# A change to a kernel

A Trainium2 kernel in raw Bass. Each change is traced through the code before it is run; then its result is given, and at the end why.

## The inputs

From the reference program:

~~~python
kernel_name = 'mk_seq_postln_d1_jaxref_r4_1a40e1'
_drawn_inputs = setup_inputs
def setup_inputs(seed: int=0):
    np.random.seed(seed)
    _w = jnp.asarray
    def _L0_attn_setup():
        import jax, jax.numpy as jnp
        import numpy as np
        import math
        B, N, E, D = (4, 2048, 256, 64)
        key = jax.random.key(seed)
        kx, kq, kk, kv, ko = jax.random.split(key, 5)
        x = jax.random.normal(kx, (B, N, E), dtype=jnp.float32)
        wq = jnp.sign(jax.random.normal(kq, (D, E), dtype=jnp.float32)) / math.sqrt(E)
        wk = jnp.sign(jax.random.normal(kk, (D, E), dtype=jnp.float32)) / math.sqrt(E)
        wv = jnp.sign(jax.random.normal(kv, (D, E), dtype=jnp.float32)) / math.sqrt(E)
        wo = jnp.sign(jax.random.normal(ko, (E, D), dtype=jnp.float32)) / math.sqrt(D)
        return {'x': x, 'wq': wq, 'wk': wk, 'wv': wv, 'wo': wo}
    _L0_attn_in = _L0_attn_setup()
    def _L0_ffn_setup():
        import jax, jax.numpy as jnp
        import numpy as np
        D_IN, D_HID = (256, 1024)
        def _ternary(key, shape):
            return jax.random.randint(key, shape, -1, 2).astype(jnp.float32)
        def _tlin(x, w, s):
            return jnp.einsum('bsi,oi->bso', x, w) * s
        key = jax.random.key(seed)
        ks = jax.random.split(key, 12)
        inv = lambda fan: 1.0 / np.sqrt(fan).astype(np.float32)
        return {'x': jax.random.normal(ks[0], (4, 512, D_IN), dtype=jnp.float32), 'w1_w': _ternary(ks[1], (D_HID, D_IN)), 'w1_s': jax.random.uniform(ks[2], (D_HID,), dtype=jnp.float32) * inv(D_IN), 'w2_w': _ternary(ks[3], (D_HID, D_IN)), 'w2_s': jax.random.uniform(ks[4], (D_HID,), dtype=jnp.float32) * inv(D_IN), 'h1_w': _ternary(ks[5], (D_HID, D_HID)), 'h1_s': jax.random.uniform(ks[6], (D_HID,), dtype=jnp.float32) * inv(D_HID), 'h2_w': _ternary(ks[7], (D_HID, D_HID)), 'h2_s': jax.random.uniform(ks[8], (D_HID,), dtype=jnp.float32) * inv(D_HID), 'w3_w': _ternary(ks[9], (D_IN, D_HID)), 'w3_s': jax.random.uniform(ks[10], (D_IN,), dtype=jnp.float32) * inv(D_HID)}
    _L0_ffn_in = _L0_ffn_setup()
    _d = {'L0_attn_x': _L0_attn_in['x'], 'L0_attn_wq': _L0_attn_in['wq'], 'L0_attn_wk': _L0_attn_in['wk'], 'L0_attn_wv': _L0_attn_in['wv'], 'L0_attn_wo': _L0_attn_in['wo'], 'L0_ffn_w1_w': _L0_ffn_in['w1_w'], 'L0_ffn_w1_s': _L0_ffn_in['w1_s'], 'L0_ffn_w2_w': _L0_ffn_in['w2_w'], 'L0_ffn_w2_s': _L0_ffn_in['w2_s'], 'L0_ffn_h1_w': _L0_ffn_in['h1_w'], 'L0_ffn_h1_s': _L0_ffn_in['h1_s'], 'L0_ffn_h2_w': _L0_ffn_in['h2_w'], 'L0_ffn_h2_s': _L0_ffn_in['h2_s'], 'L0_ffn_w3_w': _L0_ffn_in['w3_w'], 'L0_ffn_w3_s': _L0_ffn_in['w3_s']}
    _x0 = _d['L0_attn_x']
    _d['L0_attn_x'] = jax.random.normal(jax.random.fold_in(jax.random.key(seed), 1), (1, 4096, 256), dtype=_x0.dtype)
    del _x0
    return _d
def setup_inputs(seed=0):
    import zlib
    import numpy as np
    out = dict(_drawn_inputs(seed))
    spreads = {}
    factors = {'L0_ffn_w1_w': 8.0,
     'L0_ffn_w1_s': 8.0,
     'L0_ffn_w2_w': 8.0,
     'L0_ffn_w2_s': 8.0,
     'L0_ffn_h1_w': 8.0,
     'L0_ffn_h1_s': 8.0,
     'L0_ffn_h2_w': 8.0,
     'L0_ffn_h2_s': 8.0,
     'L0_ffn_w3_w': 8.0,
     'L0_ffn_w3_s': 8.0}
    for name, (base, spread) in spreads.items():
        noise = np.random.default_rng([zlib.crc32(name.encode()), seed]).standard_normal(out[name].shape)
        drawn = base * np.exp(spread * noise) if base else spread * noise
        out[name] = jnp.asarray(drawn.astype(out[name].dtype))
    for name, factor in factors.items():
        out[name] = (out[name] * factor).astype(out[name].dtype)
    return out
~~~

## The kernel

This version passes the check below. Parts that the changes do not touch are left out, as marked.

~~~python
import math
import concourse.bass as bass
from concourse import mybir
from contextlib import ExitStack
P = 128
TOK, E, D, HID = 4096, 256, 64, 1024
BLK = 512
NB = TOK // BLK
NP = NB // 2
TPB = BLK // P
EC = E // P
HC = HID // P
# ... lines 13 to 15 left out
CTX_SCALE = math.sqrt(3.0 / D)
NCST = 2
WCH = 1024
W1_AT, W2_AT = 0, EC * HID
NPROD = 7
USES = 18
# ... lines 22 to 27 stand in the diff
def n_bits(what, i):
    upto = BIT_ORDER.index((what, i)) + 1
    return sum(2 if kind == "sums" else 1 for kind, _ in BIT_ORDER[:upto])
# ... lines 31 to 36 stand in the diff
KV_BANK = (0, 1, 3, 0, 1, 3, 0, 1)
WARM_MIDDLE = 5
def quarters(p):
    return (0, 1, 2, 3, 4, 5) if p % 2 == 0 else (1, 0, 3, 2, 5, 4)
def homes(p, l):
    a, b, c, d, e, f = quarters(p)
    return (a, b, c, d, e, f) if l == 0 else (f, e, b, a, c, d)
def slot_of(p, u):
    return (u - 2 if p == NP - 1 and u >= 16 else u) % SLOTS
# ... lines 46 to 51 left out
def build(nc, xT_in, xr_in, wkv_src, wq_in, wo_in, w1_in, w2_in, h1_in, h2_in, w3_src, sc_in, s3_in, out):
# ... lines 53 to 55 left out
    with ctx:
        def sem(name):
            return ctx.enter_context(nc.semaphore(name))
# ... lines 59 to 70 left out
        w3 = sb("w3", [P, HC, E], f32r)
# ... lines 72 to 77 left out
        R = [sb(f"R{i}", [P, 2, KH, BLK], f32r) for i in range(SLOTS)]
        xr_at = top[0]
        xr = sb("xr", [P, 4, TPB * E])
        x1T_at = top[0]
        x1T = [sb(f"x1T{i}", [P, 2, EC, BLK], f32r) for i in range(2)]
        qs = [sb(f"qs{i}", [P, BLK], f32r) for i in range(2)]
# ... lines 84 to 86 left out
        T1s = sb("T1s", [2 * D, 2, E], f32r)
        beside5_at = top[0]
        s3b = sb("s3b", [P, E])
        sb("beside5_rest", [P, BLK - E])
        sc = sb("sc", [P, 4, HC])
        ident = sb("ident", [P, P])
        ones = sb("ones", [P, 1])
        nhalf = sb("nhalf", [P, TPB])
        eps = sb("eps", [P, TPB])
        nones = sb("nones", [P, TPB])
        shift = sb("shift", [P, 2, TPB])
        st = [sb(f"st{i}", [P, 2, TPB, 6]) for i in range(2)]
        mv = [sb(f"mv{i}", [P, 2, TPB, 2]) for i in range(2)]
        ve = [sb(f"ve{i}", [P, 2, TPB]) for i in range(2)]
        rstd = [sb(f"rstd{i}", [P, 2, TPB]) for i in range(2)]
# ... lines 102 to 124 left out
        ps = ctx.enter_context(nc.psum_tensor("ps", [P, 8, BLK], f32))
        A, B = 0, 4
# ... lines 127 to 132 left out
        xT_here = [sem(f"xT_in{f}") for f in range(NB)]
        q_raw, q_stored = sem("q_raw"), sem("q_stored")
        wq_rounded, xhi_done, xlo_done = sem("wq_rounded"), sem("xhi_done"), sem("xlo_done")
        xf_in = [sem(f"xf_in{i}") for i in range(4)]
# ... lines 137 to 151 left out
        q_ready, qhi_done, qlo_done = sem("q_ready"), sem("qhi_done"), sem("qlo_done")
        op_tile, op_ready, tr_ready = sem("op_tile"), sem("op_ready"), sem("tr_ready")
# ... lines 154 to 166 left out
        last_norm = [sem(f"last_norm{i}") for i in range(2)]
        tile_scaled = sem("tile_scaled")
        tile_sum = [sem(f"tile_sum{i}") for i in range(2)]
        tile_stats = [sem(f"tile_stats{i}") for i in range(2)]
        tile_aggr = [sem(f"tile_aggr{i}") for i in range(2)]
        tile_ve = [sem(f"tile_ve{i}") for i in range(2)]
        tile_rstd = [sem(f"tile_rstd{i}") for i in range(2)]
# ... lines 174 to 192 left out
        def xf_rows(b):
            return 16 if b < 4 else 48
        UNIT_STORED = 32
        def rows_bank(b):
            if b < NB - 2:
                return A + 2 * (b % 2)
            return B + 2 * (b % 2)
# ... lines 200 to 205 stand in the diff
            return x.rearrange("p (t c n) -> p c t n", c=EC, t=TPB)
# ... lines 207 to 213 stand in the diff
        def _(sp):
            sources = (h1_in, h2_in)
            def load_xT(f):
                sp.dma_start(xT[f][:, :], xT_in[:, f * TPB * E:(f + 1) * TPB * E]).then_inc(xT_here[f], 16)
            def store_q(b):
                sp.wait_ge(q_raw, b - 1)
                sp.dma_start(q_dram[:, b - 4, :], q_stage[b - 4][:, :]).then_inc(q_stored, 16)
            def load_q(b):
                sp.wait_ge(q_stored, 16 * (NB - 4))
                sp.dma_start(xr[:, b % 4, 0:BLK], q_dram[:, b - 4, :]).then_inc(xf_in[b % 4], 16)
            def load_rows(b):
                sp.dma_start(xr[:, b % 4, :], xr_in[:, b * TPB * E:(b + 1) * TPB * E]).then_inc(xf_in[b % 4], 16)
            def load_rows_late(b):
                sp.wait_ge(qlo_done, b + 1)
# ... lines 228 to 260 left out
            def store_block(b):
                if b == NB - 2:
# ... lines 263 to 265 left out
                sp.dma_start(out[:, b * TPB * E:(b + 1) * TPB * E], xr[:, b % 4, :]).then_inc(stored[b % 2], 16)
            sp.dma_start(xT[0][:, 0:E], xT_in[:, 0:E]).then_inc(x_first, 16)
            sp.dma_start(xT[0][:, E:TPB * E], xT_in[:, E:TPB * E]).then_inc(xT_here[0], 16)
            load_xT(1)
            for f in range(2, NB):
# ... lines 271 to 324 left out
            for p in range(1, NP):
# ... lines 326 to 338 left out
                if p < NP - 1:
                    for b in (2 * p + 2, 2 * p + 3):
                        sp.wait_ge(qlo_done, b + 1)
# ... lines 342 to 344 left out
            store_block(NB - 2)
            for q in range(TPB):
                sp.wait_ge(*((tile_norm[1], q + 1) if q < TPB - 1 else (last_norm[1], 1)))
                at = (NB - 1) * TPB * E + q * E
                sp.dma_start(out[:, at:at + E], xr[:, 3, q * E:(q + 1) * E]).then_inc(stored[1], 16)
# ... lines 350 to 352 left out
        def _(pool):
            nc.gpsimd.memset(ident[:, :], 0.0).then_inc(made, 1)
            pool.wait_ge(made, 1)
            nc.gpsimd.affine_select(out=ident[:, :], in_=ident[:, :], compare_op=ALU.not_equal, fill=1.0, base=0,
                                    pattern=[[-1, P]], channel_multiplier=1).then_inc(made, 1)
            nc.gpsimd.memset(ones[:, :], 1.0).then_inc(made, 1)
            nc.gpsimd.memset(nhalf[:, :], -0.5).then_inc(made, 1)
            nc.gpsimd.memset(eps[:, :], EPS).then_inc(made, 1)
# ... lines 361 to 363 left out
            def combine_first(i):
                w11, w21, _, w22 = (unit[i][:, a, :] for a in range(4))
                pool.wait_ge(unit_in[i], 16)
                pool.wait_ge(bits_done, n_bits("whole", i))
                if i >= 6:
                    pool.wait_ge(h_made, 2 * HC)
                nc.gpsimd.tensor_tensor(beside[i][:, :], w11, w21, ALU.subtract).then_inc(combo_step, 1)
                pool.wait_ge(combo_step, 3 * i + 1)
                nc.gpsimd.tensor_tensor(w21, w21, w22, ALU.add).then_inc(combo_step, 1)
            def combine_second(i):
                w11, w21, w12_, _ = (unit[i][:, a, :] for a in range(4))
                pool.wait_ge(combo_step, 3 * i + 2)
                nc.gpsimd.tensor_tensor(w11, w21, w11, ALU.subtract).then_inc(combo_step, 1)
                pool.wait_ge(combo_step, 3 * i + 3)
                nc.gpsimd.tensor_tensor(w12_, w12_, w11, ALU.subtract).then_inc(combos_made, 1)
            def combine(i):
                combine_first(i)
                combine_second(i)
            def inverse_deviation(ln, n):
                k = (n - ln) % 2
                pool.wait_ge(aggr_done[ln], n)
                nc.gpsimd.tensor_tensor(ve[ln][:, k, :], mv[ln][:, k, :, 1], eps[:, :], ALU.add).then_inc(ve_done[ln], 1)
                pool.wait_ge(ve_done[ln], n)
                nc.gpsimd.tensor_tensor(rstd[ln][:, k, :], ve[ln][:, k, :], nhalf[:, :], ALU.pow).then_inc(rstd_done[ln], 1)
            def lo_of_last(c):
# ... lines 389 to 391 left out
                nc.gpsimd.tensor_tensor(r[:, 1, c, :], quarter[operand_home(p, u)][:, c, :], r[:, 0, c, :].bitcast(f32),
                                        ALU.subtract).then_inc(lo_tail, 1)
            def shift_of_block():
                pool.wait_ge(tile_norm[0], ACT_TILES[0])
                nc.gpsimd.tensor_tensor(shift[:, 0, :], mv[1][:, 0, :, 0], nones[:, :], ALU.mult).then_inc(shift_half, 1)
                pool.wait_ge(shift_half, 1)
                pool.wait_ge(rstd_done[1], NB - 1)
                nc.gpsimd.tensor_tensor(shift[:, 0, :], shift[:, 0, :], rstd[1][:, 0, :], ALU.mult).then_inc(shift_done, 1)
            def shift_of_tile(ln, q):
                pool.wait_ge(tile_rstd[ln], q + 1)
# ... lines 402 to 414 stand in the diff
                else:
                    pool.wait_ge(gelu_done, n_gelu(2 * p, (0, 1, 3, 2)[which], c))
            def differences(p, l):
                L = 2 * p + l
                x11, _, x12, x22, t2 = (quarter[i] for i in homes(p, l)[:5])
                for c in range(KH):
                    quarter_made(p, l, 0, c)
                    quarter_made(p, l, 2, c)
                    nc.gpsimd.tensor_tensor(x12[:, c, :], x12[:, c, :], x11[:, c, :], ALU.subtract).then_inc(t_done, 1)
# ... lines 424 to 427 left out
                    elif p > 0:
# ... lines 429 to 432 left out
                    nc.gpsimd.tensor_tensor(t2[:, c, :], x22[:, c, :], x12[:, c, :], ALU.subtract).then_inc(t_done, 1)
            def further_differences(p, l):
                L, u0 = 2 * p + l, NPROD * l
                x11, x21, _, _, t2 = (quarter[i] for i in homes(p, l)[:5])
                for c in range(KH):
                    pool.wait_ge(lo_done, n_split(p, u0, c))
                    pool.wait_ge(t_done, n_t(L, 2 * c + 1))
                    nc.gpsimd.tensor_tensor(x11[:, c, :], t2[:, c, :], x11[:, c, :], ALU.subtract).then_inc(t_done, 1)
                for c in range(KH):
                    pool.wait_ge(lo_done, n_split(p, u0 + 1, c))
# ... lines 443 to 453 stand in the diff
                differences(p, 0)
                if p > 0:
                    inverse_deviation(1, 2 * p)
                further_differences(p, 0)
                if p == 0:
                    for i in range(KH + 1, NU):
                        combine(i)
# ... lines 461 to 472 left out
        def _(act):
# ... lines 474 to 483 left out
            def copy_kvt(f):
                act.wait_ge(kvt_ready, f - 1)
                nc.scalar.copy(kvT[f % 2][:, :], ps[:, KV_BANK[f], :]).then_inc(kvt_out, 1)
# ... lines 487 to 498 left out
            def bits_of_whole(i):
                act.wait_ge(unit_in[i], 16)
                bits(unit[i][:, 0:3:2, :].bitcast(u16).rearrange("p a (n two) -> p a n two", two=2)[:, :, :, 0], 1 + i // KH, i % KH)
# ... lines 502 to 510 left out
            def raw_q(b):
                act.wait_ge(q_ready, b + 1)
                nc.scalar.copy(xr[:, b, 0:BLK] if b < 4 else q_stage[b - 4][:, :], ps[:, Q_BANK[b], :]).then_inc(q_raw, 1)
            def hi_of_q(b):
                if b < 2:
                    act.wait_ge(q_ready, b + 1)
                elif b == 2:
                    act.wait_ge(op_tile, TPB)
                else:
                    act.wait_ge(op_ready, max(b - 2, 1))
                if b in (2, 3):
                    act.wait_ge(q_raw, b - 1)
                elif b >= 4:
                    act.wait_ge(xf_in[b % 4], Q_HERE)
                nc.scalar.copy(qs[b % 2][:, :], ps[:, Q_BANK[b], :] if b < 2 else xr[:, b % 4, 0:BLK]).then_inc(qhi_done, 1)
            def hi_of_transposed(b, bank):
                act.wait_ge(tr_ready, b + 1)
                if b in (2, 3):
                    act.wait_ge(unit_out[b + 4], UNIT_STORED)
                for c in range(EC):
                    nc.scalar.copy(x1T[b % 2][:, 0, c, :], ps[:, bank + c, :]).then_inc(trhi_done, 1)
# ... lines 532 to 538 stand in the diff
                    act.wait_ge(h_made, HC * beta + j - 1)
                if beta == 2 and j == 0:
                    act.wait_ge(unit_out[6], UNIT_STORED)
                    act.wait_ge(unit_out[7], UNIT_STORED)
                nc.scalar.activation(sg[:, j % 2, :], ps[:, base + (2 * j) % 4, :], ACT.Silu, scale=sc[:, 0, j:j + 1]).then_inc(silu_done, 1)
            def slot_free(p, u):
# ... lines 545 to 552 left out
                elif u < 2 * NPROD:
                    act.wait_ge(prod, n_prod(2 * p + u // NPROD, u % NPROD, KH - 1))
                elif u < 16:
                    act.wait_ge(w3a, p + 1)
                elif u == 16:
# ... lines 558 to 560 left out
            def hi(p, u, c):
# ... lines 562 to 564 left out
                elif n in (2, 3, 4, 5):
                    act.wait_ge(t_done, n_t(L, t_of(n, c)))
                elif u < NPROD:
# ... lines 568 to 575 left out
            def copy_out(L, i, j):
# ... lines 577 to 579 left out
                elif L > 0:
# ... lines 581 to 588 left out
                nc.scalar.copy(U[:, 1 if i == 2 else 0, j, :], ps[:, B + j, :]).then_inc(cp_done, 1)
            def gelu(p, l, i, j):
# ... lines 591 to 593 left out
                if i == 0:
# ... lines 595 to 598 left out
                    elif p > 0:
# ... lines 600 to 616 left out
                nc.scalar.activation(quarter[dst][:, j, :], src, ACT.Gelu, scale=sc[:, 2 + l, chunk:chunk + 1]).then_inc(gelu_done, 1)
            def hidden(p, l):
# ... lines 619 to 639 left out
                for j in range(KH):
                    copy_out(L, 2, j)
                    hi(p, u0 + 5, j)
                    if L == 0 and j == 1:
                        bits_of_whole(7)
                if more:
                    for i in range(2):
# ... lines 647 to 650 left out
                        else:
                            hi_of_transposed(2 * p + 2 + i, A + 2 * i)
# ... lines 653 to 670 left out
                for j in range(KH):
# ... lines 672 to 674 left out
                    elif not more:
# ... lines 676 to 679 left out
            nc.scalar.activation(rstd[1][:, 0, 0:1], ones[:, :], ACT.Silu)
# ... lines 681 to 697 left out
            raw_q(3)
            for f in range(5, NB):
                copy_kvt(f)
            bits_of_whole(0)
            raw_q(4)
            act.wait_ge(t1_ready, 1)
# ... lines 704 to 716 stand in the diff
                if j == 0:
                    bits_of_whole(2)
                if 2 <= j <= 3:
                    bits_of_sums(0, range(j - 2, j - 1))
                if j == TR1_AFTER:
                    hi_of_transposed(1, 6)
                if j >= KH:
                    hi(0, 0, j - KH)
                if j == 5:
                    bits_of_whole(3)
            for j in range(HC):
                silu(1, j, A)
                if j <= 1:
                    bits_of_sums(1, range(j, j + 1))
                if j == 2:
                    bits_of_whole(4)
# ... lines 733 to 735 left out
            nc.scalar.activation(rstd[1][:, 0, 0:1], ones[:, :], ACT.Gelu)
            for p in range(NP):
                hidden(p, 0)
                hidden(p, 1)
                if p < NP - 1:
                    beta = 2 * p + 2
                    for j in range(HC):
                        silu(beta, j, B)
                        hi(p, 15 + j // KH, j % KH)
                    for j in range(HC):
                        silu(beta + 1, j, B)
# ... lines 747 to 752 left out
            for q in range(TPB):
                normalise_tile(1, NB - 2, q, ACT_TILES[0] + 1, tail_norm)
            for q in range(TPB - 1):
                normalise_tile(1, NB - 1, q, ACT_TILES[0] + q + 2, tile_norm[1])
        @block.vector
        def _(dve):
            def flag_out(s):
                dve.wait_ge(flagsum, s + 1)
                nc.vector.tensor_reduce(fsum[:, s:s + 1], flag_at(s), AX.X, ALU.max).then_inc(fsum_done, 1)
                dve.wait_ge(fsum_done, s + 1)
                nc.vector.tensor_scalar(flag[:, s:s + 1], fsum[:, s:s + 1], 0.0, None, ALU.is_gt).then_inc(flag_done, 1)
            def lo_of_q(b):
                lower = slice(D, 2 * D)
                raw = ps[lower, Q_BANK[b], :] if b < 2 else xr[lower, b % 4, 0:BLK]
                dve.wait_ge(qhi_done, b + 1)
                nc.vector.tensor_tensor(qs[b % 2][lower, :], raw, qs[b % 2][lower, :].bitcast(f32), ALU.subtract).then_inc(qlo_done, 1)
            def low_x(f):
# ... lines 770 to 772 left out
                nc.vector.tensor_tensor(tiles_of(xlo[f]), tiles_of(xT[f]), xhi[f % 4].bitcast(f32).rearrange("p c (t n) -> p c t n", t=TPB),
                                        ALU.subtract).then_inc(xlo_done, 1)
            def lo_of_transposed(b, bank):
                for c in range(EC):
                    dve.wait_ge(trhi_done, b * EC + (c + 1))
                    nc.vector.tensor_tensor(x1T[b % 2][:, 1, c, :], ps[:, bank + c, :], x1T[b % 2][:, 0, c, :].bitcast(f32),
                                            ALU.subtract).then_inc(trlo_done, 1)
            def residual1(b, bank):
                dve.wait_ge(op_ready, b)
                dve.wait_ge(xf_in[b % 4], xf_rows(b))
                nc.vector.tensor_tensor(xr[:, b % 4, :], ps[:, bank:bank + 2, :].rearrange("p a n -> p (a n)"),
                                        xr[:, b % 4, :], ALU.add).then_inc(sum_done[0], 1)
            def residual2(b):
# ... lines 786 to 791 left out
                nc.vector.tensor_tensor(scaled, rows_of(b), s3b[:, :].unsqueeze(1).broadcast_to([P, TPB, E]),
                                        ALU.mult).then_inc(w3_used, 1)
                dve.wait_ge(w3_used, b + 1)
                nc.vector.tensor_tensor(xr[:, b % 4, :], scaled.rearrange("p t e -> p (t e)"), xr[:, b % 4, :],
                                        ALU.add).then_inc(sum_done[1], 1)
            def stats(ln, b, n, tiles=range(TPB)):
                y = xr[:, b % 4, :].rearrange("p (t e) -> p t e", e=E)
                dve.wait_ge(sum_done[ln], n)
                if n > 2:
                    dve.wait_ge(norm_done[ln], n - 2)
                elif b == 2:
                    dve.wait_ge(tile_norm[0], ACT_TILES[0])
                    dve.wait_ge(last_norm[0], TPB - ACT_TILES[0])
                for q in tiles:
                    last = nc.vector.bn_stats(st[ln][:, b % 2, q, :], y[:, q, :])
                if tiles[-1] < TPB - 1:
                    return
                last.then_inc(stats_done[ln], 1)
                dve.wait_ge(stats_done[ln], n)
                for q in range(TPB):
                    last = nc.vector.bn_aggr(mv[ln][:, b % 2, q, :], st[ln][:, b % 2, q, :])
                last.then_inc(aggr_done[ln], 1)
            def normalise(ln, b, n):
                y = xr[:, b % 4, :].rearrange("p (t e) -> p t e", e=E)
                dve.wait_ge(rstd_done[ln], n)
                for q in range(TPB):
                    last = nc.vector.tensor_scalar(y[:, q, :], y[:, q, :], mv[ln][:, b % 2, q, 0:1], rstd[ln][:, b % 2, q:q + 1],
                                                   ALU.subtract, ALU.mult)
                last.then_inc(norm_done[ln], 1)
            def gate(p, beta, j, base):
# ... lines 822 to 825 left out
                nc.vector.scalar_tensor_tensor(quarter[dst][:, j % KH, :], ps[:, base + (2 * j + 1) % 4, :], sc[:, 1, j:j + 1],
                                               sg[:, j % 2, :], ALU.mult, ALU.mult).then_inc(h_made, 1)
            def lo(p, u, c):
                r = R[slot_of(p, u)]
                dve.wait_ge(hi_done, n_split(p, u, c))
                nc.vector.tensor_tensor(r[:, 1, c, :], quarter[operand_home(p, u)][:, c, :], r[:, 0, c, :].bitcast(f32),
                                        ALU.subtract).then_inc(lo_done, 1)
# ... lines 833 to 838 left out
            def add_first(L, j):
                dve.wait_ge(cp_done, n_copy(L, 0, j))
                dve.wait_ge(prod, n_prod(L, 1, j))
                nc.vector.tensor_tensor(U[:, 0, j, :], ps[:, A + j, :], U[:, 0, j, :], ALU.add).then_inc(add_done, 1)
            def add_fourth(L, j):
                dve.wait_ge(cp_done, n_copy(L, 2, j))
                dve.wait_ge(prod, n_prod(L, 5, j))
                nc.vector.tensor_tensor(U[:, 1, j, :], ps[:, A + j, :], U[:, 1, j, :], ALU.add).then_inc(add_done, 1)
            def add_third(L, j):
                dve.wait_ge(cp_done, n_copy(L, 1, j))
                dve.wait_ge(prod, n_prod(L, 6, j))
                nc.vector.tensor_tensor(U[:, 0, j, :], ps[:, A + j, :], U[:, 0, j, :], ALU.add).then_inc(add_done, 1)
            def hidden(p, l):
# ... lines 852 to 880 left out
                if more:
                    for i in range(2):
# ... lines 883 to 886 left out
                        else:
                            lo_of_transposed(a + i, A + 2 * i)
                for j in range(KH):
                    lo(p, u0 + 6, j)
                if L == 0:
                    flag_out(4)
                for j in range(KH + 1):
                    if j < KH:
                        add_fourth(L, j)
                    if L == 0 and j == KH - 1:
                        residual1(a, B)
                    if j > 0:
                        lo(p, u0 + 7, j - 1)
                if L == 0:
                    residual1(b, B + 2)
                if l == 0 and p > 0 and more:
                    residual1(a, B)
                    residual1(b, B + 2)
                if p == 0 and l == 1:
                    flag_out(6)
# ... lines 907 to 909 left out
                if l == 1 and not more:
                    residual2(NB - 2)
# ... lines 912 to 917 left out
                else:
                    for j in range(KH):
                        add_third(L, j)
                        if j < 2:
                            stats(1, NB - 2, NB - 1, (range(2), range(2, TPB))[j])
# ... lines 923 to 930 left out
            for f in range(NB):
# ... lines 932 to 934 left out
                nc.vector.tensor_copy(kv[f % 2][:, :], ps[:, KV_BANK[f], :]).then_inc(kv_out, 1)
                if f == 0:
                    low_x(0)
                    flag_out(0)
                elif f == 1:
# ... lines 940 to 944 left out
                elif f <= 4:
                    if f == 4:
                        lo_of_q(1)
                    low_x(f + 3)
            dve.wait_ge(et_ready, NB)
            nc.vector.tensor_copy(ET[:, :, :], ps[0:D, 2, 0:D].unsqueeze(1).broadcast_to([D, 2, D])).then_inc(et_out, 1)
            dve.wait_ge(t1_ready, 1)
# ... lines 952 to 981 stand in the diff
            for j in range(HC):
                gate(0, 0, j, A)
                if j == 0:
                    stats(0, 1, 1)
                if j == 2:
# ... lines 987 to 991 left out
            for j in range(HC):
                if j == KH:
                    dve.wait_ge(q_stored, 16 * (NB - 4))
                gate(0, 1, j, A)
                if j == 0:
                    lo(0, 0, KH - 1)
                if j == 5:
                    flag_out(2)
                if j % 2 == 1:
                    both_parts(j // 2)
            for p in range(NP):
                hidden(p, 0)
                hidden(p, 1)
                if p < NP - 1:
                    beta = 2 * p + 2
                    for j in range(HC):
                        gate(p + 1, beta, j, B)
# ... lines 1009 to 1012 left out
                    for j in range(HC):
                        gate(p + 1, beta + 1, j, B)
                        if j < KH:
                            lo(p, 17, j)
                        else:
# ... lines 1018 to 1024 stand in the diff
                for n in pieces:
                    b, part, c = n // 4, n // 2 % 2, n % 2
# ... lines 1027 to 1033 stand in the diff
                    last = nc.tensor.matmul(ps[:, Q_BANK[b], :], wqr[:, c, :] if view is exact else wq[:, c, :], view(x),
                                            start=part == 0 and c == 0, stop=part == 1 and c == 1)
                    if part == 1 and c == 1:
                        last.then_inc(q_ready, 1)
            def kv_products(f):
                if f == 0:
# ... lines 1040 to 1043 left out
                for q in range(TPB):
                    if f == 0 and q == 1:
                        pe.wait_ge(xT_here[0], 16)
                    for c in range(EC):
                        last = nc.tensor.matmul(ps[:, f % 2, q * P:(q + 1) * P], xt[:, q, c, :], wkv[:, c, :],
                                                start=c == 0, stop=c == EC - 1)
                last.then_inc(kv_ready, 1)
            def kv_transposed(f, view):
                if f > 2:
                    pe.wait_ge(kv_out, f - 2)
                for part in range(2):
                    pe.wait_ge(*((xhi_done, f + 1) if part == 0 else (xlo_done, n_xlo(f))))
                    for c in range(EC):
                        x = xhi[f % 4][:, c, :] if part == 0 else tiles_of(xlo[f])[:, c, :, :]
                        last = nc.tensor.matmul(ps[:, KV_BANK[f], :], wkvr[:, c, :] if view is exact else wkv[:, c, :], view(x),
                                                start=part == 0 and c == 0, stop=part == 1 and c == 1)
                last.then_inc(kvt_ready, 1)
            def kv_turned(f):
                pe.wait_ge(kvt_out, f - 1)
                for q in range(TPB):
                    last = nc.tensor.transpose(ps[:, KV_BANK[f], q * P:(q + 1) * P], kvT[f % 2][:, q * P:(q + 1) * P], ident[:, :])
                last.then_inc(kv_ready, 1)
            def energy(f):
                pe.wait_ge(kv_out, f + 1)
                for q in range(TPB):
                    k, v = kv[f % 2][:, q * P:q * P + D], kv[f % 2][:, q * P + D:(q + 1) * P]
                    last = nc.tensor.matmul(ps[0:D, 2, 0:D], v, k, start=(f == 0 and q == 0),
                                            stop=(f == NB - 1 and q == TPB - 1))
                last.then_inc(et_ready, 1)
# ... lines 1073 to 1084 stand in the diff
                    last = attention_tile(b, q, to(q))
                last.then_inc(op_ready, 1)
            def transposed_tile(b, q, bank):
                y = xr[:, b % 4, :].rearrange("p (t e) -> p t e", e=E)
                for c in range(EC):
                    last = nc.tensor.transpose(ps[:, bank + c, q * P:(q + 1) * P], y[:, q, c * P:(c + 1) * P], ident[:, :])
                return last
            def transposes(b, bank):
                pe.wait_ge(norm_done[0], b)
                for q in range(TPB):
                    last = transposed_tile(b, q, bank)
                last.then_inc(tr_ready, 1)
            def flag_sum(s):
                pe.wait_ge(bits_done, n_bits(*(("wq", 0), ("w12", 1), ("whole", KH - 1), ("sums", KH - 1), ("whole", NU - 1),
                                               ("sums", NU - 1), ("w3", 1))[s]))
                if s < FLAGS - 1:
                    row, col, n = ((0, BITS - 2, 2), (0, 0, 2), (1, 0, KH), (1, KH, 2 * KH), (2, 0, KH), (2, KH, 2 * KH))[s]
                    at = lowf[:, row, col:col + n]
                else:
                    at = lowf[:, :, :].rearrange("p s c -> p (s c)")
                nc.tensor.matmul(flag_at(s), ones[:, :], at, start=True, stop=True).then_inc(flagsum, 1)
# ... lines 1106 to 1124 left out
            def l1_free(beta, t):
                p = beta // 2
                if t >= 4:
                    u = t - 4
                    pe.wait_ge(silu_done if u % 2 == 0 else h_made, HC * beta + u // 2 + 1)
                elif beta % 2 == 1:
                    pe.wait_ge(silu_done if t % 2 == 0 else h_made, HC * (beta - 1) + HC - 1 + t // 2)
                elif beta > 0:
                    pe.wait_ge(gelu_done, n_gelu(2 * p - 1, 1, t))
                elif t == 3:
                    pe.wait_ge(q_raw, NB - 2)
            def l1(beta, base, view, side=None):
                for t in range(2 * HC):
                    j, at = t // 2, (W1_AT, W2_AT)[t % 2]
                    l1_free(beta, t)
                    if beta == 0 and t < 2:
                        pe.wait_ge(w12_in[t % 2], 16)
                    for n in range(2 * EC):
                        c, part = (n % EC, n // EC) if t == 0 else (n // 2, n % 2)
                        if t == 0:
                            pe.wait_ge((trhi_done, trlo_done)[part], beta * EC + (c + 1))
                        w = view(w12[:, at + c * HID + j * P:at + c * HID + (j + 1) * P])
                        last = nc.tensor.matmul(ps[:, base + t % 4, :], w, view(x1T[beta % 2][:, part, c, :]),
                                                start=n == 0, stop=n == 2 * EC - 1)
                    last.then_inc(l1_tile, 1)
                    if side is not None:
                        side(t)
            def bank_free(p, l, n, j):
                L = 2 * p + l
                if n == 0 and l == 0:
# ... lines 1155 to 1157 left out
                    elif j == 0:
                        pe.wait_ge(h_made, 2 * HC * (p + 1))
                elif n == 0:
# ... lines 1161 to 1163 left out
                elif n == 1 and l == 0:
# ... lines 1165 to 1169 left out
                elif n == 1:
                    pe.wait_ge(add_done, n_add(L - 1, 2, j))
                elif n in (2, 3, 4):
                    pe.wait_ge(cp_done, n_copy(L, n - 2, j))
                elif n == 5:
# ... lines 1175 to 1179 left out
            def product(p, l, n, view, side=None):
                L, u = 2 * p + l, NPROD * l + n
                g = NPROD * L + n
                bank = B if n in (0, 2, 3, 4) else A
                for j in range(KH):
                    if L == 0 and n == 0 and j == KH - 1:
                        pe.wait_ge(h_made, 2 * HC)
                        flag_sum(3)
                    if L == 1 and n == 1 and j == 0:
                        pe.wait_ge(add_done, n_add(0, 2, KH - 1))
                        flag_sum(5)
# ... lines 1191 to 1195 left out
                    for k in range(KH):
# ... lines 1197 to 1199 left out
                        for part in range(2):
                            last = nc.tensor.matmul(ps[:, bank + j, :], w, view(R[slot_of(p, u)][:, part, k, :]),
                                                    start=n in (0, 1, 5) and k == 0 and part == 0,
                                                    stop=n in (1, 4, 6) and k == KH - 1 and part == 1, skip_group_check=True)
                    last.then_inc(prod, 1)
# ... lines 1205 to 1245 left out
            def w3_half(b, half, view):
# ... lines 1247 to 1256 left out
                for k in range(KH):
                    pe.wait_ge(lo_done, n_split(p, u, k))
                    w = view(w3[:, at + k, :])
                    for q in range(TPB):
                        for part in range(2):
                            last = nc.tensor.matmul(rows_of(b)[:, q, :], view(slot[:, part, k, q * P:(q + 1) * P]), w,
                                                    start=first and k == 0 and part == 0 and q % 2 == 0,
                                                    stop=not first and k == KH - 1 and part == 1, skip_group_check=True)
                if u == 15:
                    last.then_inc(w3a, 1)
                if u == 16:
                    last.then_inc(w3c, 1)
                if u == 17:
                    last.then_inc(w3b, 1)
            def w3_last(view):
                p, L = NP - 1, 2 * NP - 1
                def tile(u, q, chunks=range(KH)):
# ... lines 1274 to 1277 left out
                    for k in chunks:
                        if q == 0:
                            pe.wait_ge(*((lo_tail, k + 1) if first else (lo_done, n_split(p, 16, k))))
                        for part in range(2):
                            last = nc.tensor.matmul(tail_rows(q), view(slot[:, part, k, q * P:(q + 1) * P]), view(w3[:, at + k, :]),
                                                    start=first and k == 0 and part == 0, stop=not first and k == KH - 1 and part == 1,
                                                    skip_group_check=True)
                    if not first and KH - 1 in chunks:
                        last.then_inc(w3b, 1)
# ... lines 1287 to 1297 left out
            keep_clock(WARM_START, 3)
# ... lines 1299 to 1301 left out
            flag_sum(0)
            kv_products(1)
            energy(0)
            def front(view):
                pe.wait_ge(wq_rounded, 1)
                pe.wait_ge(wkv_rounded, 1)
                q_pieces(range(4), view)
                for f in range(2, NB):
                    kv_transposed(f, view)
                    if f <= Q_BETWEEN:
                        q_pieces(range(4 * (f - 1), 4 * f), view)
# ... lines 1313 to 1318 left out
                kv_turned(NB - 1)
                energy(NB - 2)
                q_pieces(range(16, 18), view)
                energy(NB - 1)
                pe.wait_ge(cst_in, 16 * NCST)
                q_pieces(range(18, 20), view)
                pe.wait_ge(et_out, 1)
# ... lines 1326 to 1340 stand in the diff
                return transposed_tile(0, q, 6)
            def attention_half(h):
                pe.wait_ge(qlo_done, 2)
                pe.wait_ge(q_raw, 4 + h)
                for q in (2 * h, 2 * h + 1):
                    last = attention_tile(1, q, ps[:, 4 + h, q % 2 * E:(q % 2 + 1) * E])
                return last
            def first_l1(view):
                def side(t):
                    if t == 2 * TR1_AFTER + 1:
                        pe.wait_ge(trlo_done, EC)
                        transposes(1, 6)
                def flag_side(t):
                    if t == HC:
                        pe.wait_ge(trlo_done, 2 * EC)
                        flag_sum(2)
                for q in range(TPB):
                    last = transposed_first(q)
                last.then_inc(tr_ready, 1)
                attention_half(0)
                attention_half(1).then_inc(op_ready, 1)
                l1(0, A, view, side)
                l1(1, A, view, flag_side)
# ... lines 1364 to 1366 left out
            def rest(view):
                for p in range(NP):
# ... lines 1369 to 1371 left out
                    if p < NP - 1:
                        l1(2 * p + 2, B, view)
# ... lines 1374 to 1376 left out
                        l1(2 * p + 3, B, view)
# ... lines 1378 to 1384 left out
def kernel(**inputs):
# ... lines 1386 to 1390 left out
    x = get("attn_x").reshape(P, NB, TPB, E)
    arrays = {
        "xT": x.reshape(P, NB, TPB, EC, P).transpose(4, 1, 2, 3, 0).reshape(P, TOK * EC),
        "x_rows": x.reshape(P, NB * TPB * E),
# ... lines 1395 to 1401 left out
        "w3T": get("ffn_w3_w").T.reshape(HC, P, E).transpose(1, 0, 2).reshape(P, HC * E),
# ... lines 1403 to 1408 left out
    out = nc.dram_tensor("out", (P, NB * TPB * E), mybir.dt.float32, kind="ExternalOutput").ap()
# ... lines 1410 to 1412 left out
~~~

## The check

Each version is built for the chip and then run in the instruction-level simulator with its race detector on. The run must end, and the outputs must be finite and agree with the reference within bounds. A version can fail by a data race, a semaphore race, a deadlock, NaN or inf, wrong values, a read of memory that it has not written, or a refusal by the build. The simulator fills memory that was never written with NaN and refuses most reads of bytes that still belong to an earlier tile.

## Change 1, to the kernel above

~~~diff
--- before.py
+++ after.py
@@ -22,6 +22,7 @@
 SLOTS = 3
 NU = 2 * KH
 BITS = 3 * KH
+X_TILES = 3
 BIT_ORDER = [("wkv", 0), ("wq", 0), ("whole", 0), ("w12", 0), ("w12", 1), ("whole", 1), ("whole", 2), ("sums", 0), ("whole", 3),
              ("sums", 1), ("whole", 4), ("sums", 2), ("sums", 3), ("whole", 5), ("sums", 4),
              ("whole", 6), ("whole", 7), ("sums", 5), ("sums", 6), ("sums", 7), ("w3", 0), ("w3", 1)]
@@ -31,6 +32,7 @@
 WARM_START = 7
 TR1_AFTER = 4
 ACT_TILES = (1, 3)
+TILE_GROUPS = (((0, 1), (1, 2), (2, 4)), ((0, 1), (1, 2), (2, 3), (3, 4)))
 Q_BETWEEN = 4
 FLAGS = 7
 Q_BANK = (4, 5, 6, 7, 5, 4, 5, 3)
@@ -200,6 +202,8 @@
         def rows_of(b):
             at = rows_bank(b)
             return ps[:, at:at + 2, :].rearrange("p a n -> p (a n)").rearrange("p (t e) -> p t e", e=E)
+        def first_rows(q):
+            return ps[:, q, 0:E] if q < X_TILES else xr[:, 0, q * E:(q + 1) * E]
         def tail_rows(q):
             return ps[:, (B + 2, B + 3, A, A + 1)[q], 0:E]
         def tiles_of(x):
@@ -207,7 +211,7 @@
         def low_halves(ap):
             return ap.bitcast(u16).rearrange("p (n two) -> p n two", two=2)[:, :, 0]
         def flag_at(s):
-            bank = (A + 3, A, B + 3, A + 3, B + 3, A + 3, B)[s]
+            bank = (A + 3, B + 2, B + 3, A + 3, B + 3, A + 3, B)[s]
             return ps[0:1, bank, 0:(2, 2, KH, 2 * KH, KH, 2 * KH, 4 * BITS)[s]]
         block = ctx.enter_context(nc.Block())
         @block.sync
@@ -402,13 +406,13 @@
                 nc.gpsimd.tensor_scalar(shift[:, ln, q:q + 1], mv[ln][:, ln, q, 0:1], rstd[ln][:, ln, q:q + 1], -1.0,
                                         ALU.mult, ALU.mult).then_inc(shift_done, 1)
             def inverse_deviation_tilewise(ln):
-                for q in range(TPB):
-                    pool.wait_ge(tile_aggr[ln], q + 1)
-                    nc.gpsimd.tensor_tensor(ve[ln][:, ln, q:q + 1], mv[ln][:, ln, q, 1:2], eps[:, 0:1], ALU.add).then_inc(tile_ve[ln], 1)
-                    pool.wait_ge(tile_ve[ln], q + 1)
-                    nc.gpsimd.tensor_tensor(rstd[ln][:, ln, q:q + 1], ve[ln][:, ln, q:q + 1], nhalf[:, 0:1], ALU.pow).then_inc(tile_rstd[ln], 1)
-                    if q < ACT_TILES[ln]:
-                        shift_of_tile(ln, q)
+                for n, (a, z) in enumerate(TILE_GROUPS[ln]):
+                    pool.wait_ge(tile_aggr[ln], z)
+                    nc.gpsimd.tensor_tensor(ve[ln][:, ln, a:z], mv[ln][:, ln, a:z, 1], eps[:, a:z], ALU.add).then_inc(tile_ve[ln], 1)
+                    pool.wait_ge(tile_ve[ln], n + 1)
+                    nc.gpsimd.tensor_tensor(rstd[ln][:, ln, a:z], ve[ln][:, ln, a:z], nhalf[:, a:z], ALU.pow).then_inc(tile_rstd[ln], 1)
+                    if a < ACT_TILES[ln]:
+                        shift_of_tile(ln, a)
             def quarter_made(p, l, which, c):
                 if l == 0:
                     pool.wait_ge(h_made, HC * (2 * p + which // 2) + KH * (which % 2) + c + 1)
@@ -443,11 +447,11 @@
                     nc.gpsimd.tensor_tensor(x21[:, c, :], x21[:, c, :], t2[:, c, :], ALU.subtract).then_inc(t_done, 1)
             combine(0)
             inverse_deviation_tilewise(0)
-            combine(1)
-            combine_first(2)
+            combine_first(1)
             inverse_deviation(0, 1)
+            combine_second(1)
             pool.wait_ge(norm_done[0], 1)
-            combine_second(2)
+            combine(2)
             combine(3)
             combine(4)
             for p in range(NP):
@@ -532,7 +536,7 @@
             def normalise_tile(ln, b, q, n, done):
                 y = xr[:, b % 4, q * E:(q + 1) * E]
                 act.wait_ge(shift_done, n)
-                nc.scalar.activation(y, y, ACT.Identity, bias=shift[:, b % 2, q:q + 1], scale=rstd[ln][:, b % 2, q:q + 1]).then_inc(done, 1)
+                nc.scalar.activation(y, first_rows(q) if ln == 0 else y, ACT.Identity, bias=shift[:, b % 2, q:q + 1], scale=rstd[ln][:, b % 2, q:q + 1]).then_inc(done, 1)
             def silu(beta, j, base):
                 act.wait_ge(l1_tile, 2 * HC * beta + 2 * j + 1)
                 if beta > 0 or j >= 2:
@@ -704,13 +708,13 @@
             nc.scalar.activation(T1s[:, 0, :], ps[:, 3, 0:E], ACT.Copy, scale=CTX_SCALE).then_inc(t1_hi, 1)
             for i in range(2):
                 bits_of_w12(i)
-            bits_of_whole(1)
             for q in range(ACT_TILES[0]):
                 normalise_tile(0, 0, q, q + 1, tile_norm[0])
             raw_q(5)
             raw_q(6)
             hi_of_transposed(0, 6)
             raw_q(7)
+            bits_of_whole(1)
             act.wait_ge(cst_in, 16 * NCST)
             for j in range(HC):
                 silu(0, j, A)
@@ -952,30 +956,30 @@
             dve.wait_ge(t1_hi, 1)
             nc.vector.scalar_tensor_tensor(T1s[:, 1, :], ps[:, 3, 0:E], CTX_SCALE, T1s[:, 0, :].bitcast(f32),
                                            ALU.mult, ALU.subtract).then_inc(t1_lo, 1)
-            def normalised_tilewise(ln, b, add, between=None):
-                y = xr[:, b % 4, :].rearrange("p (t e) -> p t e", e=E)
-                for q in range(TPB):
-                    add(q, y[:, q, :]).then_inc(tile_sum[ln], 1)
-                    dve.wait_ge(tile_sum[ln], q + 1)
-                    nc.vector.bn_stats(st[ln][:, ln, q, :], y[:, q, :]).then_inc(tile_stats[ln], 1)
-                    dve.wait_ge(tile_stats[ln], q + 1)
-                    nc.vector.bn_aggr(mv[ln][:, ln, q, :], st[ln][:, ln, q, :]).then_inc(tile_aggr[ln], 1)
-                if between is not None:
-                    between()
-                for q in range(ACT_TILES[ln], TPB):
-                    dve.wait_ge(tile_rstd[ln], q + 1)
-                    nc.vector.tensor_scalar(y[:, q, :], y[:, q, :], mv[ln][:, ln, q, 0:1], rstd[ln][:, ln, q:q + 1],
-                                            ALU.subtract, ALU.mult).then_inc(last_norm[ln], 1)
-            def attention_residual(q, y):
-                dve.wait_ge(op_tile, q + 1)
-                return nc.vector.tensor_tensor(y, ps[:, q, 0:E], y, ALU.add)
+            def tile_statistics(ln, q, y):
+                nc.vector.bn_stats(st[ln][:, ln, q, :], y).then_inc(tile_stats[ln], 1)
+                dve.wait_ge(tile_stats[ln], q + 1)
+                nc.vector.bn_aggr(mv[ln][:, ln, q, :], st[ln][:, ln, q, :]).then_inc(tile_aggr[ln], 1)
+            def tile_normalised(ln, b, q, y, group):
+                dve.wait_ge(tile_rstd[ln], group + 1)
+                nc.vector.tensor_scalar(xr[:, b % 4, q * E:(q + 1) * E], y, mv[ln][:, ln, q, 0:1], rstd[ln][:, ln, q:q + 1],
+                                        ALU.subtract, ALU.mult).then_inc(last_norm[ln], 1)
             def down_residual(q, y):
                 dve.wait_ge(w3b, NP - 1 + q + 1)
                 nc.vector.tensor_tensor(scaled[:, q, :], tail_rows(q), s3b[:, :], ALU.mult).then_inc(tile_scaled, 1)
                 dve.wait_ge(tile_scaled, q + 1)
                 return nc.vector.tensor_tensor(y, scaled[:, q, :], y, ALU.add)
-            dve.wait_ge(xf_in[0], xf_rows(0))
-            normalised_tilewise(0, 0, attention_residual, lambda: flag_out(1))
+            for q in range(TPB):
+                dve.wait_ge(op_tile, q + 1)
+                if q >= X_TILES:
+                    dve.wait_ge(xf_in[0], xf_rows(0))
+                    nc.vector.tensor_tensor(first_rows(q), ps[:, q, 0:E], first_rows(q), ALU.add).then_inc(tile_sum[0], 1)
+                    dve.wait_ge(tile_sum[0], q - X_TILES + 1)
+                tile_statistics(0, q, first_rows(q))
+            tile_normalised(0, 0, 1, first_rows(1), 1)
+            flag_out(1)
+            for q in range(2, TPB):
+                tile_normalised(0, 0, q, first_rows(q), 2)
             lo_of_transposed(0, 6)
             residual1(1, 4)
             dve.wait_ge(cst_in, 16 * NCST)
@@ -1018,7 +1022,12 @@
                             lo(p + 1, 0, j - KH)
                     for c in range(KH):
                         lo(p + 1, 1, c)
-            normalised_tilewise(1, NB - 1, down_residual)
+            for q in range(TPB):
+                y = xr[:, 3, q * E:(q + 1) * E]
+                down_residual(q, y).then_inc(tile_sum[1], 1)
+                dve.wait_ge(tile_sum[1], q + 1)
+                tile_statistics(1, q, y)
+            tile_normalised(1, NB - 1, TPB - 1, xr[:, 3, (TPB - 1) * E:TPB * E], TPB - 1)
         @block.tensor
         def _(pe):
             def q_pieces(pieces, view):
@@ -1027,7 +1036,7 @@
                     if part == 0 and c == 0:
                         pe.wait_ge(xhi_done, b + 1)
                         if b >= 4:
-                            pe.wait_ge(*((qlo_done, 2), (qlo_done, 1), (q_raw, 3), (tile_sum[0], TPB))[b - 4])
+                            pe.wait_ge(*((qlo_done, 2), (qlo_done, 1), (q_raw, 3), (tile_sum[0], TPB - X_TILES))[b - 4])
                     if part == 1 and c == 0:
                         pe.wait_ge(xlo_done, n_xlo(b))
                     x = xhi[b % 4][:, c, :] if part == 0 else tiles_of(xlo[b])[:, c, :, :]
@@ -1073,12 +1082,17 @@
             def keep_clock(n, bank):
                 for _ in range(n):
                     nc.tensor.matmul(ps[:, bank, :], zeros[:, 0:P], zeros[:, :], start=True, stop=True)
-            def attention_tile(b, q, to):
+            def attention_tile(b, q, to, alone=True):
                 for part in range(2):
                     if b == 0 and q == 0:
                         pe.wait_ge((t1_hi, t1_lo)[part], 1)
-                    last = nc.tensor.matmul(to, qs[b % 2][:, q * P:(q + 1) * P], T1s[:, part, :], start=part == 0, stop=part == 1)
+                    last = nc.tensor.matmul(to, qs[b % 2][:, q * P:(q + 1) * P], T1s[:, part, :], start=alone and part == 0, stop=part == 1,
+                                            skip_group_check=not alone)
                 return last
+            def first_x(q):
+                if q == 0:
+                    pe.wait_ge(xf_in[0], xf_rows(0))
+                nc.tensor.matmul(ps[:, q, 0:E], ident[:, :], xr[:, 0, q * E:(q + 1) * E], start=True, stop=False, skip_group_check=True)
             def attention_out(b, to):
                 pe.wait_ge(qlo_done, b + 1)
                 for q in range(TPB):
@@ -1326,15 +1340,15 @@
                 pe.wait_ge(fsum_done, 1)
                 nc.tensor.matmul(ps[:, 3, 0:E], ET[:, :, :].rearrange("p a d -> p (a d)"), wo[:, :],
                                  start=True, stop=True).then_inc(t1_ready, 1)
-                q_pieces(range(20, 24), view)
+                for q in range(X_TILES):
+                    first_x(q)
                 pe.wait_ge(qlo_done, 1)
                 for q in range(TPB):
-                    attention_tile(0, q, ps[:, q, 0:E]).then_inc(op_tile, 1)
-                q_pieces(range(24, 28), view)
+                    attention_tile(0, q, ps[:, q, 0:E], q >= X_TILES).then_inc(op_tile, 1)
+                q_pieces(range(20, 28), view)
                 pe.wait_ge(q_raw, 2)
+                flag_sum(1)
                 keep_clock(WARM_MIDDLE, 7)
-                pe.wait_ge(tile_sum[0], 1)
-                flag_sum(1)
                 q_pieces(range(28, 32), view)
             def transposed_first(q):
                 pe.wait_ge(*((tile_norm[0], q + 1) if q < ACT_TILES[0] else (last_norm[0], q - ACT_TILES[0] + 1)))
~~~

### Trace

1. Hunks in order.
- Constants `X_TILES = 3` and `TILE_GROUPS`.
- `first_rows(q)`: PSUM banks 0, 1, 2 for q<3, `xr[:, 0, 3E:4E]` for q=3.
- `flag_at(1)` moves from bank 0 to bank B+2=6.
- Pool `inverse_deviation_tilewise` works by groups (`tile_aggr`, `tile_ve`, `tile_rstd`, `shift`).
- Pool `combine(1)` is split around `inverse_deviation(0, 1)`, and `combine_first(2)` comes later.
- ACT `normalise_tile` reads `first_rows(q)` for ln 0.
- ACT `bits_of_whole(1)` moves behind `raw_q(7)`.
- DVE `normalised_tilewise` becomes `tile_statistics` and `tile_normalised`, with fewer `tile_sum[0]` increments.
- PE: the `tile_sum[0]` wait becomes 1; `first_x` is added; attention tiles accumulate; pieces 20 to 23 and `flag_sum(1)` move.
- DVE tail for block NB-1 is written out.

2. Pool groups. For ln 0 the groups wait `tile_aggr[0]` at 1, 2, 4, and `tile_ve[0]` and `tile_rstd[0]` reach 1, 2, 3. `shift_of_tile(0, 0)` runs only for a=0 (ACT_TILES[0]=1) and waits `tile_rstd` 1. DVE passes group 1 for tile 1 (wait 2) and group 2 for tiles 2 and 3 (wait 3). `mv[ln][:, ln, 2:4, 1]`, `eps[:, 2:4]` and `ve[..., 2:4]` are all [128, 2]. For ln 1 there are four groups of one; shifts come at a=0, 1, 2; the last DVE tile waits 4. `last_norm[1]` reaches 1, as SP waits `(last_norm[1], 1)`. Counts agree.

3. Normalisation counts for ln 0. `last_norm[0]` receives 1, 2, 3 from tiles 1, 2, 3. `transposed_first(q)` waits `q - ACT_TILES[0] + 1`, which is 1, 2, 3, and `stats` for b=2 waits 3. These hold.

4. Is the accumulation in banks 0, 1, 2 sound? `first_x(q)` has `start=True`; both attention parts then have `start=False` since `alone` is false, so the result is x + part 0 + part 1. The Trainium skill's PSUM page states that the starting matmul clears the bits of the whole bank in the quadrants it writes and that later ones add. Each of the three groups owns its bank, and no other matmul enters banks 0 to 2 between. q=3 keeps `start` on part 0, in bank 3.

5. Are older contents of those banks finished? Banks 0 and 1 last held KV_BANK[6] and KV_BANK[7]; `energy(NB-1)` waits `kv_out` at NB, after DVE copied both. Bank 2 held the energy sum; `pe.wait_ge(et_out, 1)` precedes `first_x`. Bank 3 held T1; tile 0 waits `t1_hi` and `t1_lo`, the two readers, before tile 3 is issued.

6. Operands of `first_x`: `ident` was used earlier by `kv_turned`; `xr[:, 0]` is awaited by `xf_in[0]` at `xf_rows(0)`=16. `raw_q` starts at block 2, as `store_q` and `hi_of_q` count `q_raw` from b-1, so no raw q lands in `xr[:, 0]` at this stage. Both operands are SBUF and fp32, [128,128] against [128,256], legal. Could SP issue that load only after something PE now does later? The issue point is left out. In the old order it already preceded `raw_q(5)`, which follows tile 0's normalisation on ACT; a dependency on block 5's products is not shown.

7. Do writes to `xr[:, 0]` race with PE's read of x? ACT writes tile 0 after `shift_done`, which follows `tile_rstd`, `tile_aggr` and `op_tile` 1. DVE writes tiles 1 and 2 after similar chains. `op_tile` sits on a matmul behind all `first_x`, and the skill's TensorE page says matmuls complete in program order. Ordered.

8. Are banks 0 to 2 read too late for their next writer? Readers: bn_stats on DVE, then ACT on bank 0, DVE on banks 1 and 2. Next writer is `l1(0, A, ...)`, after all `transposed_first` waits, hence after `tile_norm[0]` 1 and `last_norm[0]` 3. In bank 0, ACT comes after DVE's stats through `tile_aggr`. `flag_sum(1)` no longer touches bank 0. VectorE and ScalarE may read fp32 PSUM, and each instruction has one PSUM tensor input.

9. Bank 3. `q_pieces(28..31)` writes Q_BANK[7]=3 after `tile_sum[0]` ≥ 1. The only increment is from q=3's add (4-3=1), which read bank 3. Tile 3's later reads are from `xr`. The DVE wait `q - X_TILES + 1` is 1, matching.

10. Moved `q_pieces(20..27)`: block 5 to bank 4 waits `qlo_done` 1; block 6 to bank 5 waits `q_raw` 3, that is `raw_q(4)`, which ACT issues before tile 0's normalisation. `raw_q(5)` and `raw_q(6)` come after it on ACT. `attention_half` waits `q_raw` 4 and 5 before writing banks 4 and 5. `keep_clock(WARM_MIDDLE, 7)` is n=5 on bank 7, freed by `q_raw` 2, `raw_q(3)`.

11. Flag 1 in bank 6. Its older content, q of block 2, was copied by `raw_q(2)`, covered by `q_raw` 2 just before `flag_sum(1)`. Question: `transposed_first(0)` writes `ps[:, 6, 0:128]` after `tile_norm[0]` 1 only, while DVE's `flag_out(1)` comes after tile 1's normalisation. Does anything hold PE? `first_l1(view)` applies `view` to `w12`, and flag 1 is the one summed over the w12 bits, so the choice of `view` needs `flag[:, 1]`, written behind the reduction that reads bank 6. The dispatch lines are left out. The same form is needed for flag 0: `front(view)` lets `kv_transposed(2)` write bank 3, where flag 0 lies, in the passing version. The transposes are inside `first_l1`, so the choice precedes them.

12. Could this wait deadlock? `flag_sum(1)` needs bits up to `("w12", 1)`, all issued on ACT before tile 0's normalisation. DVE reaches `flag_out(1)` after tile statistics and group 1, which need only attention tiles. No cycle.

13. Moved `bits_of_whole(1)`: it still comes after w12 and before whole 2, as BIT_ORDER lists. Pool's `combine_first(1)` waits on it after finishing the tile-wise work ACT needs. ACT reaches it after `tr_ready` 1 and `q_ready` 8, neither of which needs Pool's `combine`. Then `inverse_deviation(0, 1)` waits `aggr_done`, from `stats(0, 1, 1)` behind the first gate; the silu it needs follows the moved bits. `combo_step`: 3 after unit 0, then 4 and 5, and `combine_second(1)` waits 5 and 6. Order of increments is unchanged.

14. Tail: `down_residual`, statistics and the last normalise keep their waits; ACT tiles 0 to 2 use `y` for ln 1.

15. Weighing: counts, banks and accumulation flags agree. The riskiest access is the transposes over flag 1 in bank 6, closed by `first_l1(view)` depending on flag 1, with its dispatch unseen; SP's load point is a smaller doubt. The forecast is a pass.

Verdict before the run: it passes the check (chance of passing: 80 in 100).

### Result

The version passed the check.

## Why change 1 passed

A near version failed with a data race:

~~~text
PsumBankConflict: PSUM bank conflict (core 0): DVE READ(ps) and the earlier PE WRITE(ps) both use PSUM bank 0, partitions 0-31, and nothing orders them: the earlier instruction is PE instruction #133 and engine DVE is only synchronized with PE instructions through #131.
Prior Instruction I-4665 :  PE Matmult out=[dt.float32@ps_set+256:[[4096, 128], [1, 256]]] in=[dt.float32r@T1s_69_set+256:[[512, 128], [1, 256]], dt.float32r@qs0_65_set+128:[[512, 128], [1, 128]]] start_tensor_calc=False stop_tensor_calc=True tile_size=(128, 128) tile_position=(0, 0)  update:S[op_tile]++1
[cut]
~~~

From that version to this one (the hunks that bear on the fault; 7 others are left out):

~~~diff
--- before.py
+++ after.py
@@ -23,4 +23,5 @@
 NU = 2 * KH
 BITS = 3 * KH
+X_TILES = 3
 BIT_ORDER = [("wkv", 0), ("wq", 0), ("whole", 0), ("w12", 0), ("w12", 1), ("whole", 1), ("whole", 2), ("sums", 0), ("whole", 3),
              ("sums", 1), ("whole", 4), ("sums", 2), ("sums", 3), ("whole", 5), ("sums", 4),
@@ -203,5 +204,5 @@
             return ps[:, at:at + 2, :].rearrange("p a n -> p (a n)").rearrange("p (t e) -> p t e", e=E)
         def first_rows(q):
-            return ps[:, q // 2, q % 2 * E:(q % 2 + 1) * E]
+            return ps[:, q, 0:E] if q < X_TILES else xr[:, 0, q * E:(q + 1) * E]
         def tail_rows(q):
             return ps[:, (B + 2, B + 3, A, A + 1)[q], 0:E]
@@ -971,4 +972,8 @@
             for q in range(TPB):
                 dve.wait_ge(op_tile, q + 1)
+                if q >= X_TILES:
+                    dve.wait_ge(xf_in[0], xf_rows(0))
+                    nc.vector.tensor_tensor(first_rows(q), ps[:, q, 0:E], first_rows(q), ALU.add).then_inc(tile_sum[0], 1)
+                    dve.wait_ge(tile_sum[0], q - X_TILES + 1)
                 tile_statistics(0, q, first_rows(q))
             tile_normalised(0, 0, 1, first_rows(1), 1)
@@ -1031,6 +1036,6 @@
                     if part == 0 and c == 0:
                         pe.wait_ge(xhi_done, b + 1)
-                        if b in (4, 5):
-                            pe.wait_ge(qlo_done, 6 - b)
+                        if b >= 4:
+                            pe.wait_ge(*((qlo_done, 2), (qlo_done, 1), (q_raw, 3), (tile_sum[0], TPB - X_TILES))[b - 4])
                     if part == 1 and c == 0:
                         pe.wait_ge(xlo_done, n_xlo(b))
@@ -1088,5 +1093,5 @@
                 if q == 0:
                     pe.wait_ge(xf_in[0], xf_rows(0))
-                nc.tensor.matmul(first_rows(q), ident[:, :], xr[:, 0, q * E:(q + 1) * E], start=True, stop=False, skip_group_check=True)
+                nc.tensor.matmul(ps[:, q, 0:E], ident[:, :], xr[:, 0, q * E:(q + 1) * E], start=True, stop=False, skip_group_check=True)
             def attention_out(b, to):
                 pe.wait_ge(qlo_done, b + 1)
@@ -1336,12 +1341,14 @@
                 nc.tensor.matmul(ps[:, 3, 0:E], ET[:, :, :].rearrange("p a d -> p (a d)"), wo[:, :],
                                  start=True, stop=True).then_inc(t1_ready, 1)
-                for q in range(TPB):
+                for q in range(X_TILES):
                     first_x(q)
                 pe.wait_ge(qlo_done, 1)
                 for q in range(TPB):
-                    attention_tile(0, q, first_rows(q), alone=False).then_inc(op_tile, 1)
-                q_pieces(range(20, 32), view)
-                pe.wait_ge(q_raw, 3)
+                    attention_tile(0, q, ps[:, q, 0:E], q >= X_TILES).then_inc(op_tile, 1)
+                q_pieces(range(20, 28), view)
+                pe.wait_ge(q_raw, 2)
                 flag_sum(1)
+                keep_clock(WARM_MIDDLE, 7)
+                q_pieces(range(28, 32), view)
             def transposed_first(q):
                 pe.wait_ge(*((tile_norm[0], q + 1) if q < ACT_TILES[0] else (last_norm[0], q - ACT_TILES[0] + 1)))
~~~

The break in the near version is a PSUM bank shared by tiles of the first residual. DVE starts reading tile q after `dve.wait_ge(op_tile, q + 1)`, while PE goes straight on to tile q+1.

`ps[:, q, 0:E] if q < X_TILES` gives tiles 0, 1 and 2 banks 0, 1 and 2, and tile 3 accumulates in bank 3. PE's next tile is therefore always in another bank. DVE's add drains bank 3, and `(tile_sum[0], TPB - X_TILES)`, a wait for 1, holds block 7's q products until then.

The near version had `ps[:, q // 2, q % 2 * E:(q % 2 + 1) * E]`, which puts tiles 0 and 1 both in bank 0. The message names PE #133, writing `ps_set+256` from `qs0_65_set+128` and `T1s_69_set+256`: tile 1's second part. DVE was synchronized only through #131, by count tile 0's last matmul. The DVE read is cut; likely it is tile 0's `bn_stats`. Different columns do not help.

The deciding rule is the skill's PSUM page: two engines on one bank and quadrant must be ordered, whatever the address. The message applies it to partitions 0-31.

On a chip. No chip run of this version is shown, and a pass in the simulator leaves that open.

The trace in hindsight. The forecast was right. Step 4's "Each of the three groups owns its bank" carries the decisive fact, though it was used there for accumulation flags; no step sets PE's write of tile q+1 against DVE's read of tile q. Steps 8 and 9 close the later writers.

Step 12 is false: "which need only attention tiles". Tile 3 also waits `xf_in[0]`, and group 1 comes from Pool after `combine(0)`, which waits `unit_in[0]` and the bits of whole 0. ACT issues those bits before tile 0's normalisation, so there is still no cycle. Step 13's "neither of which needs Pool's `combine`" is false in the same way: `tr_ready` 1 waits on `tile_norm[0]` and `last_norm[0]`, whose group values Pool makes only after `combine(0)`. `combine(0)` does not need the moved bits of whole 1, so that order does not close a cycle either.

Step 6 (the load's issue point) and step 11 (the dispatch on flag 1) rested on left-out lines; the pass settles both for the simulator.

To carry over. When matmul tiles are read from PSUM one by one as PE continues, check that each later tile written lies in another bank (or quadrant) than the one being read, or is ordered after that read, because unordered accesses to disjoint columns of one bank still conflict.
